# Slot count of the SBUF tag shared by the attention outputs and the odd-block FFN hidden tiles

A Trainium2 kernel in Tile, reviewed for correctness before it was run.

## The reference

~~~python
import numpy as np
import jax
import jax.numpy as jnp
def _softmax(x, axis=-1):
    return jax.nn.softmax(x, axis=axis)
def _gelu(x):
    return jax.nn.gelu(x, approximate=True)
def _silu(x):
    return jax.nn.silu(x)
def _sigmoid(x):
    return jax.nn.sigmoid(x)
def _layernorm(x, axis=-1, eps=1e-05):
    m = jnp.mean(x, axis=axis, keepdims=True)
    v = jnp.var(x, axis=axis, keepdims=True)
    return (x - m) / jnp.sqrt(v + eps)
def _scatter_add(tgt, idx, src, axis=0):
    return tgt.at[idx].add(src)
def _segment_sum(src, seg, n):
    return jax.ops.segment_sum(src, seg, n)
kernel_name = 'mk_seq_postln_d1_jaxref_r4_7253f3'
def setup_inputs(seed: int=0):
    np.random.seed(seed)
    _w = jnp.asarray
    def _L0_attn_setup():
        import jax, jax.numpy as jnp
        import numpy as np
        B, N, C, H = (4, 2048, 256, 16)
        D = C // H
        EPS = 1e-05
        key = jax.random.key(seed)
        ks = jax.random.split(key, 10)
        s = 1.0 / np.sqrt(C)
        return {'x': jax.random.normal(ks[0], (B, N, C), jnp.float32), 'Wq': jax.random.uniform(ks[1], (C, C), jnp.float32, -s, s), 'bq': jax.random.uniform(ks[2], (C,), jnp.float32, -s, s), 'Wk': jax.random.uniform(ks[3], (C, C), jnp.float32, -s, s), 'bk': jax.random.uniform(ks[4], (C,), jnp.float32, -s, s), 'Wv': jax.random.uniform(ks[5], (C, C), jnp.float32, -s, s), 'bv': jax.random.uniform(ks[6], (C,), jnp.float32, -s, s), 'Wo': jax.random.uniform(ks[7], (C, C), jnp.float32, -s, s), 'bo': jax.random.uniform(ks[8], (C,), jnp.float32, -s, s), 'ln_g': jnp.ones((C,), jnp.float32), 'ln_b': jnp.zeros((C,), jnp.float32)}
    _L0_attn_in = _L0_attn_setup()
    def _L0_ffn_setup():
        import jax, jax.numpy as jnp
        import numpy as np
        LN_EPS = 1e-05
        def layer_norm(x, g, b):
            mu = jnp.mean(x, axis=-1, keepdims=True)
            var = jnp.mean(jnp.square(x - mu), axis=-1, keepdims=True)
            return (x - mu) * jax.lax.rsqrt(var + LN_EPS) * g + b
        def ternary_quant(w):
            scale = 1.0 / jnp.clip(jnp.mean(jnp.abs(w)), 1e-05)
            wq = jnp.clip(jnp.round(w * scale), -1.0, 1.0) / scale
            return w + jax.lax.stop_gradient(wq - w)
        key = jax.random.key(seed)
        ks = jax.random.split(key, 3)
        dim, hidden = (256, 1024)
        B, S = (8, 256)
        x = jax.random.normal(ks[0], (B, S, dim), dtype=jnp.float32)
        w1 = jax.random.normal(ks[1], (hidden, dim), dtype=jnp.float32) * 0.02
        w2 = jax.random.normal(ks[2], (dim, hidden), dtype=jnp.float32) * 0.02
        return {'x': x, 'ln1_g': jnp.ones((dim,), jnp.float32), 'ln1_b': jnp.zeros((dim,), jnp.float32), 'w1': w1, 'b1': jnp.zeros((hidden,), jnp.float32), 'ln2_g': jnp.ones((hidden,), jnp.float32), 'ln2_b': jnp.zeros((hidden,), jnp.float32), 'w2': w2, 'b2': jnp.zeros((dim,), jnp.float32)}
    _L0_ffn_in = _L0_ffn_setup()
    _d = {'L0_attn_x': _L0_attn_in['x'], 'L0_attn_Wq': _L0_attn_in['Wq'], 'L0_attn_bq': _L0_attn_in['bq'], 'L0_attn_Wk': _L0_attn_in['Wk'], 'L0_attn_bk': _L0_attn_in['bk'], 'L0_attn_Wv': _L0_attn_in['Wv'], 'L0_attn_bv': _L0_attn_in['bv'], 'L0_attn_Wo': _L0_attn_in['Wo'], 'L0_attn_bo': _L0_attn_in['bo'], 'L0_attn_ln_g': _L0_attn_in['ln_g'], 'L0_attn_ln_b': _L0_attn_in['ln_b'], 'L0_ffn_ln1_g': _L0_ffn_in['ln1_g'], 'L0_ffn_ln1_b': _L0_ffn_in['ln1_b'], 'L0_ffn_w1': _L0_ffn_in['w1'], 'L0_ffn_b1': _L0_ffn_in['b1'], 'L0_ffn_ln2_g': _L0_ffn_in['ln2_g'], 'L0_ffn_ln2_b': _L0_ffn_in['ln2_b'], 'L0_ffn_w2': _L0_ffn_in['w2'], 'L0_ffn_b2': _L0_ffn_in['b2']}
    _x0 = _d['L0_attn_x']
    _d['L0_attn_x'] = jax.random.normal(jax.random.fold_in(jax.random.key(seed), 1), (8, 1024, 256), dtype=_x0.dtype)
    del _x0
    return _d
def reference(L0_attn_x, L0_attn_Wq, L0_attn_bq, L0_attn_Wk, L0_attn_bk, L0_attn_Wv, L0_attn_bv, L0_attn_Wo, L0_attn_bo, L0_attn_ln_g, L0_attn_ln_b, L0_ffn_ln1_g, L0_ffn_ln1_b, L0_ffn_w1, L0_ffn_b1, L0_ffn_ln2_g, L0_ffn_ln2_b, L0_ffn_w2, L0_ffn_b2):
    def _L0_attn_ref(x, Wq, bq, Wk, bk, Wv, bv, Wo, bo, ln_g, ln_b):
        import jax, jax.numpy as jnp
        import numpy as np
        B, N, C, H = (4, 2048, 256, 16)
        D = C // H
        EPS = 1e-05
        b, n, c = x.shape
        q = x @ Wq.T + bq
        k = x @ Wk.T + bk
        v = x @ Wv.T + bv
        split = lambda z: z.reshape(b, n, H, D).transpose(0, 2, 1, 3)
        q, k, v = (split(q), split(k), split(v))
        q = jax.nn.softmax(q, axis=-1)
        k = jax.nn.softmax(k, axis=-2)
        state = jnp.einsum('bhnd,bhne->bhde', k, v)
        out = jnp.einsum('bhnd,bhde->bhne', q, state)
        out = out.transpose(0, 2, 1, 3).reshape(b, n, c)
        mu = out.mean(-1, keepdims=True)
        var = out.var(-1, keepdims=True)
        out = (out - mu) * jax.lax.rsqrt(var + EPS) * ln_g + ln_b
        return out @ Wo.T + bo
    def _L0_ffn_ref(x, ln1_g, ln1_b, w1, b1, ln2_g, ln2_b, w2, b2):
        import jax, jax.numpy as jnp
        import numpy as np
        LN_EPS = 1e-05
        def layer_norm(x, g, b):
            mu = jnp.mean(x, axis=-1, keepdims=True)
            var = jnp.mean(jnp.square(x - mu), axis=-1, keepdims=True)
            return (x - mu) * jax.lax.rsqrt(var + LN_EPS) * g + b
        def ternary_quant(w):
            scale = 1.0 / jnp.clip(jnp.mean(jnp.abs(w)), 1e-05)
            wq = jnp.clip(jnp.round(w * scale), -1.0, 1.0) / scale
            return w + jax.lax.stop_gradient(wq - w)
        h = layer_norm(x, ln1_g, ln1_b)
        h = jnp.einsum('bsd,hd->bsh', h, ternary_quant(w1)) + b1
        h = jax.nn.gelu(h, approximate=False)
        h = layer_norm(h, ln2_g, ln2_b)
        out = jnp.einsum('bsh,dh->bsd', h, ternary_quant(w2)) + b2
        return out
    x = L0_attn_x
    x = _layernorm(x + _L0_attn_ref(x, L0_attn_Wq, L0_attn_bq, L0_attn_Wk, L0_attn_bk, L0_attn_Wv, L0_attn_bv, L0_attn_Wo, L0_attn_bo, L0_attn_ln_g, L0_attn_ln_b), axis=-1)
    x = _layernorm(x + _L0_ffn_ref(x, L0_ffn_ln1_g, L0_ffn_ln1_b, L0_ffn_w1, L0_ffn_b1, L0_ffn_ln2_g, L0_ffn_ln2_b, L0_ffn_w2, L0_ffn_b2), axis=-1)
    return x
_drawn_inputs = setup_inputs
def setup_inputs(seed=0):
    import zlib
    import numpy as np
    out = dict(_drawn_inputs(seed))
    spreads = {'L0_attn_ln_g': (1.0, 0.2),
     'L0_attn_ln_b': (0.0, 0.1),
     'L0_ffn_ln1_g': (1.0, 0.2),
     'L0_ffn_ln1_b': (0.0, 0.1),
     'L0_ffn_b1': (0.0, 0.1),
     'L0_ffn_ln2_g': (1.0, 0.2),
     'L0_ffn_ln2_b': (0.0, 0.1),
     'L0_ffn_b2': (0.0, 0.1)}
    factors = {'L0_attn_bq': 8.0, 'L0_attn_bk': 8.0}
    for name, (base, spread) in spreads.items():
        noise = np.random.default_rng([zlib.crc32(name.encode()), seed]).standard_normal(out[name].shape)
        drawn = base * np.exp(spread * noise) if base else spread * noise
        out[name] = jnp.asarray(drawn.astype(out[name].dtype))
    for name, factor in factors.items():
        out[name] = (out[name] * factor).astype(out[name].dtype)
    return out
~~~

## The kernel before

This version deadlocked:

~~~text
DeadlockException: Deadlock detected!
Tile h_1_2_3343 (needed by I-3351, InstActivation from kernel.py::516) is waiting for a slot of tag 'y' of pool 'big' (bufs=4); all of that tag's slots are held by h_1_0_3218, h_1_1_3274, y_14_3049, y_15_3201.
Tile pt2_4_3392 (needed by I-3393, InstMatmult from kernel.py::535) is waiting for a slot of tag 'tp' of pool 'ps' (bufs=2); all of that tag's slots are held by pt2_3_3353, pth_2_0_3384.
If the tiles on a line above must be live at the same time, raise bufs= for their tag or give some of them another tag.
  line 762, in kernel: with _tile.TileContext(nc) as tc:
~~~

~~~python
from contextlib import ExitStack
import concourse.bass as bass
import concourse.tile as tile
from concourse import mybir
from concourse.masks import make_identity
from concourse._compat import with_exitstack
F32 = mybir.dt.float32
I32 = mybir.dt.int32
F32R = mybir.dt.float32r
AF = mybir.ActivationFunctionType
ALU = mybir.AluOpType
AX = mybir.AxisListType
P = 128
EPS = 1e-5
ROUND = 12582912.0
RSQRT_SEED = float(0x5F3759DF)
@with_exitstack
def attn_ffn_postln_kernel(
    ctx: ExitStack,
    tc: tile.TileContext,
    x: bass.AP,
    wqkv: bass.AP,
    wo: bass.AP,
    w1: bass.AP,
    w2: bass.AP,
    rows: bass.AP,
    cols: bass.AP,
    out: bass.AP,
):
    nc = tc.nc
    B, N, C = x.shape
    HID = w1.shape[1]
    D = 16
    H = C // D
    KC = C // P
    HC = HID // P
    NT = N // P
    G = 4
    NB = NT // G
    TB = G * P
    const = ctx.enter_context(tc.tile_pool(name="const", bufs=1))
    xpool = ctx.enter_context(tc.tile_pool(name="xpool", bufs=1))
    small = ctx.enter_context(tc.tile_pool(name="small", bufs=4))
    big = ctx.enter_context(tc.tile_pool(name="big", bufs=1))
    ps = ctx.enter_context(tc.tile_pool(name="ps", bufs=2, space=bass.MemoryType.PSUM))
    wqkv_sb = const.tile([P, KC, 3 * C], F32, name="wqkv_sb")
    wo_sb = const.tile([P, KC, C], F32, name="wo_sb")
    t1 = const.tile([P, KC, HID], F32R, name="t1")
    t2 = const.tile([P, HC, C], F32R, name="t2")
    rows_sb = const.tile([P, 3, C], F32, name="rows_sb")
    cols_sb = const.tile([P, cols.shape[1]], F32, name="cols_sb")
    xs = [xpool.tile([P, NT, C], F32, tag=f"x{b}", name=f"x{b}") for b in range(B)]
    x0 = x[0].rearrange("(p t) c -> p t c", p=P)
    w3 = wqkv.rearrange("(k p) o -> p k o", p=P)
    bkv = const.tile([P, 2 * KC], F32, name="bkv")
    nc.sync.dma_start(xs[0][:, 0:G, :], x0[:, 0:G, :])
    nc.scalar.dma_start(wqkv_sb[:, :, C : 2 * C], w3[:, :, C : 2 * C])
    with nc.allow_non_contiguous_dma("two vectors of 256"):
        nc.gpsimd.dma_start(bkv, rows[C : 3 * C].rearrange("(i p) -> p i", p=P))
    nc.scalar.dma_start(wqkv_sb[:, :, 0:C], w3[:, :, 0:C])
    nc.gpsimd.dma_start(rows_sb[:, 0, :], rows[0:C].partition_broadcast(P))
    nc.sync.dma_start(xs[0][:, G:NT, :], x0[:, G:NT, :])
    nc.scalar.dma_start(cols_sb, cols)
    nc.scalar.dma_start(wo_sb, wo.rearrange("(k p) o -> p k o", p=P))
    nc.scalar.dma_start(wqkv_sb[:, :, 2 * C :], w3[:, :, 2 * C :])
    nc.gpsimd.dma_start(
        rows_sb[:, 1:3, :].rearrange("p a c -> p (a c)"),
        rows[3 * C : 5 * C].partition_broadcast(P),
    )
    for b in range(1, B):
        nc.sync.dma_start(xs[b], x[b].rearrange("(p t) c -> p t c", p=P))
    bq_b, bo_b, b2_b = rows_sb[:, 0, :], rows_sb[:, 1, :], rows_sb[:, 2, :]
    ln_g, ln_b = cols_sb[:, 0:2], cols_sb[:, 2:4]
    ln1_g, ln1_b = cols_sb[:, 4:6], cols_sb[:, 6:8]
    ln2_g, ln2_b = cols_sb[:, 8:16], cols_sb[:, 16:24]
    ident = const.tile([P, P], F32, name="ident")
    make_identity(nc, ident)
    ones = const.tile([P, P], F32, name="ones")
    nc.vector.memset(ones, 1.0)
    mask = const.tile([P, P], F32, name="mask")
    nc.gpsimd.memset(mask, 1.0)
    mask3 = mask.rearrange("p (h d) -> p h d", d=D)
    nc.gpsimd.affine_select(
        out=mask3, in_=mask3, compare_op=ALU.is_ge, fill=0.0, base=0,
        pattern=[[-D, P // D], [0, D]], channel_multiplier=1,
    )
    nc.gpsimd.affine_select(
        out=mask3, in_=mask3, compare_op=ALU.is_ge, fill=0.0, base=D - 1,
        pattern=[[D, P // D], [0, D]], channel_multiplier=-1,
    )
    def finish_all(steps):
        while True:
            try:
                next(steps)
            except StopIteration as end:
                return end.value
    def rsqrt(v, name):
        n = v.shape[1]
        y = small.tile([P, 2 * NT], F32, tag="ny", name=f"ny_{name}")[:, :n]
        t = small.tile([P, 2 * NT], F32, tag="nt", name=f"nt_{name}")[:, :n]
        yi = y.bitcast(I32)
        nc.vector.tensor_scalar(yi, v.bitcast(I32), 1, None, ALU.logical_shift_right)
        yield
        nc.vector.tensor_scalar(yi, yi, -1.0, RSQRT_SEED, ALU.mult, ALU.add)
        for step in range(3):
            yield
            nc.vector.tensor_tensor(t, y, y, ALU.mult)
            yield
            nc.vector.scalar_tensor_tensor(t, t, -0.5, v, ALU.mult, ALU.mult)
            yield
            nc.vector.scalar_tensor_tensor(y, t, 1.5, y, ALU.add, ALU.mult)
        return y
    gs1 = const.tile([P, KC], F32, name="gs1")
    inv2 = const.tile([P, 1], F32, name="inv2")
    brow = const.tile([P, HID], F32R, name="brow")
    ones_r = const.tile([P, P], F32R, name="ones_r")
    g2sum = const.tile([P, C], F32, name="g2sum")
    bout = const.tile([P, C], F32, name="bout")
    nc.vector.memset(ones_r.bitcast(F32), 1.0)
    def quantise(w, t_sb, inv, name):
        t_all = t_sb.rearrange("p a b -> p (a b)")
        n = t_all.shape[1]
        o = min(w.shape[1], 512)
        def pieces(what):
            for k in range(w.shape[0] // P):
                for c in range(0, w.shape[1], o):
                    piece = big.tile([P, TB], F32, tag="hA", bufs=4, name=f"{what}_{name}_{k}_{c}")
                    nc.sync.dma_start(piece[:, :o], w[k * P : (k + 1) * P, c : c + o])
                    yield k * w.shape[1] + c, piece[:, :o]
        def ahead(it):
            last = next(it)
            for piece in it:
                yield last
                last = piece
            yield last
        part = small.tile([P, 8], F32, tag="part", name=f"part_{name}")
        for i, piece in ahead(pieces("wm")):
            yield
            nc.vector.tensor_reduce(
                part[:, i // o : i // o + 1], piece, AX.X, ALU.add, apply_absolute_value=True
            )
        yield
        one = small.tile([P, 1], F32, tag="one", name=f"one_{name}")
        nc.vector.tensor_reduce(one, part[:, : n // o], AX.X, ALU.add)
        yield
        total = ps.tile([P, TB], F32, tag="tp", bufs=2, name=f"total_{name}")
        nc.tensor.matmul(total[:, 0:1], ones, one, start=True, stop=True)
        mean = small.tile([P, 1], F32, tag="mean", name=f"mean_{name}")
        nc.vector.tensor_scalar(mean, total[:, 0:1], 1.0 / (P * n), 1e-5, ALU.mult, ALU.max)
        scale = small.tile([P, 1], F32, tag="scale", name=f"scale_{name}")
        nc.vector.reciprocal(scale, mean)
        nc.vector.reciprocal(inv, scale)
        for i, piece in ahead(pieces("wq")):
            yield
            nc.vector.tensor_scalar(piece, piece, scale, 1.0, ALU.mult, ALU.min)
            nc.vector.tensor_scalar(piece, piece, -1.0, ROUND, ALU.max, ALU.add)
            nc.vector.tensor_scalar(t_all[:, i : i + o], piece, ROUND, None, ALU.subtract)
    def spread(made, cols, vec, name):
        if not made:
            made.append(big.tile([P, HC, P], F32, tag="h0", bufs=2, name=f"col_{name}"))
        for j in cols:
            nc.vector.tensor_scalar(made[0][:, j, :], ones, vec[:, j : j + 1], None, ALU.mult)
        return made[0]
    def prepare1():
        inv1 = const.tile([P, 1], F32, name="inv1")
        yield from quantise(w1, t1, inv1, "w1")
        nc.vector.tensor_scalar(gs1, ln1_g, inv1, None, ALU.mult)
        sel = const.tile([P, 1], F32, name="sel")
        nc.vector.tensor_tensor(sel, ident[:, 0:1], ident[:, 1:2], ALU.subtract)
        for j in range(0, HID, 512):
            yield
            b1_b = big.tile([P, TB], F32, tag="hA", bufs=4, name=f"b1_{j}")
            nc.sync.dma_start(
                b1_b, rows[5 * C + j : 5 * C + j + TB].partition_broadcast(P)
            )
            col = spread([], range(KC), ln1_b, f"1_{j}")
            yield
            pb = ps.tile([P, TB], F32, tag="tp", bufs=2, name=f"pb_{j}")
            for k in range(KC):
                nc.tensor.matmul(
                    pb, col[:, k, :], t1[:, k, j : j + 512].bitcast(F32),
                    start=(k == 0), stop=(k == KC - 1),
                )
            full = b1_b
            nc.vector.scalar_tensor_tensor(full, pb, inv1, b1_b, ALU.mult, ALU.add)
            yield
            hi = big.tile([P, TB], F32R, tag="hA", bufs=4, name=f"hi_{j}")
            nc.vector.tensor_copy(hi, full)
            nc.vector.tensor_scalar(full, full, ident[:, 1:2], None, ALU.mult)
            nc.vector.scalar_tensor_tensor(
                brow[:, j : j + 512], hi.bitcast(F32), sel, full, ALU.mult, ALU.add
            )
    def prepare2():
        yield from quantise(w2, t2, inv2, "w2")
        for i, vec in enumerate((ln2_g, ln2_b)):
            made = []
            for j in range(0, HC, 2):
                yield
                col = spread(made, (j, j + 1), vec, f"2_{i}")
            yield
            pg = ps.tile([P, TB], F32, tag="tp", bufs=2, name=f"ps2_{i}")
            for j in range(HC):
                nc.tensor.matmul(
                    pg[:, 0:C], col[:, j, :], t2[:, j, :].bitcast(F32),
                    start=(j == 0), stop=(j == HC - 1),
                )
            if i == 0:
                nc.vector.tensor_copy(g2sum, pg[:, 0:C])
            else:
                nc.vector.scalar_tensor_tensor(bout, pg[:, 0:C], inv2, b2_b, ALU.mult, ALU.add)
    rs2_all = const.tile([P, B * NT], F32, name="rs2_all")
    wo_c = const.tile([P, KC, C], F32, name="wo_c")
    crow = const.tile([P, C], F32, name="crow")
    def prepare0():
        yield
        col = spread([], range(KC), ln_b, "0")
        pc = ps.tile([P, TB], F32, tag="tp", bufs=2, name="ps_crow")
        for k in range(KC):
            nc.tensor.matmul(
                pc[:, 0:C], col[:, k, :], wo_sb[:, k, :], start=(k == 0), stop=(k == KC - 1)
            )
        nc.vector.tensor_tensor(crow, pc[:, 0:C], bo_b, ALU.add)
        yield
        pm = ps.tile([P, TB], F32, tag="tp", bufs=2, name="ps_mean")
        for k in range(KC):
            nc.vector.tensor_scalar(
                wo_c[:, k, :], wo_sb[:, k, :], ln_g[:, k : k + 1], None, ALU.mult
            )
            nc.tensor.matmul(
                pm[:, 0:C], ones, wo_c[:, k, :], start=(k == 0), stop=(k == KC - 1)
            )
        for k in range(KC):
            nc.vector.scalar_tensor_tensor(
                wo_c[:, k, :], pm[:, 0:C], -1.0 / C, wo_c[:, k, :], ALU.mult, ALU.add
            )
    order = ctx.enter_context(tc.manual_schedule())
    blocks = [(b, g) for b in range(B) for g in range(NB)]
    xT, q, qT, ekT, ek, pa = {}, {}, {}, {}, {}, {}
    mb, z, mx, a0, aT, sT, sm = {}, {}, {}, {}, {}, {}, {}
    ys, mvo = {}, {}
    def x_of(i):
        b, g = blocks[i]
        return xs[b][:, g * G : (g + 1) * G, :]
    def turned(dst, src, k, name):
        pt = ps.tile([P, TB], F32, tag="tp", bufs=2, name=name)
        for t in range(G):
            nc.tensor.transpose(pt[:, t * P : (t + 1) * P], src[:, t, k * P : (k + 1) * P], ident)
        nc.scalar.copy(dst, pt)
    def turn_x(i, k):
        if i >= len(blocks):
            return
        if k == 0:
            xT[i] = big.tile([P, KC, TB], F32, tag="xT", bufs=2, name=f"xT_{i}")
        turned(xT[i][:, k, :], x_of(i), k, f"ptx_{i}_{k}")
    def keys(i, c):
        b, g = blocks[i]
        if g == 0 and c == 0:
            mb[b] = small.tile([P, NB, KC], F32, tag="mb", name=f"mb_{b}")
            z[b] = small.tile([P, NB, KC], F32, tag="z", name=f"z_{b}")
        if c == 0:
            mx[i] = small.tile([P, KC], F32, tag="mx", name=f"mx_{i}")
            ekT[i] = []
        pk = ps.tile([P, TB], F32, tag="w", bufs=4, name=f"pk_{i}_{c}")
        for k in range(KC):
            nc.tensor.matmul(
                pk, wqkv_sb[:, k, C + c * P : C + (c + 1) * P], xT[i][:, k, :],
                start=(k == 0), stop=(k == KC - 1),
            )
        nc.vector.tensor_reduce(mx[i][:, c : c + 1], pk, AX.X, ALU.max)
        ekT[i].append(pk)
    def keys_exp(i):
        b, g = blocks[i]
        nb = small.tile([P, KC], F32, tag="nb", name=f"nb_{i}")
        nc.vector.tensor_tensor(mb[b][:, g, :], mx[i], bkv[:, 0:KC], ALU.add)
        more(1)
        nc.vector.tensor_tensor(nb, bkv[:, 0:KC], mb[b][:, g, :], ALU.subtract)
        dst = big.tile([P, KC, TB], F32, tag="ekT", name=f"ekT_{i}")
        for c in range(KC):
            nc.scalar.activation(
                dst[:, c, :], ekT[i][c], AF.Exp, bias=nb[:, c : c + 1],
                accum_out=z[b][:, g, c : c + 1],
            )
        ekT[i] = dst
    def turn_keys(i, t):
        if t == 0:
            ek[i] = big.tile([P, G, C], F32, tag="ek", name=f"ek_{i}")
        pt = ps.tile([P, TB], F32, tag="tp", bufs=2, name=f"pte_{i}_{t}")
        for n in range(2):
            for c in range(KC):
                nc.tensor.transpose(
                    pt[:, (n * KC + c) * P : (n * KC + c + 1) * P],
                    ekT[i][:, c, (t + n) * P : (t + n + 1) * P], ident,
                )
        nc.scalar.copy(ek[i][:, t : t + 2, :].rearrange("p t c -> p (t c)"), pt)
    def queries(i, t):
        if t == 0:
            q[i] = big.tile([P, G, C], F32, tag="q", bufs=2, name=f"q_{i}")
        pq = ps.tile([P, 2, C], F32, tag="w", bufs=4, name=f"pq_{i}_{t}")
        for n in range(2):
            for k in range(KC):
                nc.tensor.matmul(
                    pq[:, n, :], xT[i][:, k, (t + n) * P : (t + n + 1) * P],
                    wqkv_sb[:, k, 0:C], start=(k == 0), stop=(k == KC - 1),
                )
        nc.vector.tensor_tensor(
            q[i][:, t : t + 2, :], pq, bq_b.unsqueeze(1).to_broadcast([P, 2, C]), ALU.add
        )
    def heads(i):
        return q[i].rearrange("p t (h d) -> p (t h) d", d=D)
    def queries_max(i):
        qm = small.tile([P, G * H], F32, tag="qm", bufs=2, name=f"qm_{i}")
        nc.vector.tensor_reduce(qm, heads(i), AX.X, ALU.max)
        nc.gpsimd.tensor_tensor(
            heads(i), heads(i), qm.unsqueeze(2).to_broadcast([P, G * H, D]), ALU.subtract
        )
    def queries_exp(i):
        nc.scalar.activation(heads(i), heads(i), AF.Exp)
    def queries_sum(i):
        rq = small.tile([P, G * H], F32, tag="rq", bufs=2, name=f"rq_{i}")
        nc.vector.tensor_reduce(rq, heads(i), AX.X, ALU.add)
        more(1)
        nc.vector.reciprocal(rq, rq)
        nc.gpsimd.tensor_tensor(
            heads(i), heads(i), rq.unsqueeze(2).to_broadcast([P, G * H, D]), ALU.mult
        )
    def turn_queries(i, k):
        if not 0 <= i < len(blocks):
            return
        if k == 0:
            qT[i] = big.tile([P, KC, TB], F32, tag="qT", bufs=3, name=f"qT_{i}")
        turned(qT[i][:, k, :], q[i], k, f"ptq_{i}_{k}")
    def keys_x(i, c):
        if c == 0:
            pa[i] = ps.tile([P, KC, C], F32, tag="w", bufs=4, name=f"pa_{i}")
        for t in range(G):
            nc.tensor.matmul(
                pa[i][:, c, :], ek[i][:, t, c * P : (c + 1) * P], x_of(i)[:, t, :],
                start=(t == 0), stop=(t == G - 1),
            )
    def blocks_sum(b):
        m = small.tile([P, KC], F32, tag="m", name=f"m_{b}")
        nc.vector.tensor_tensor(m, mb[b][:, 0, :], mb[b][:, 1, :], ALU.max)
        e = small.tile([P, NB, KC], F32, tag="e", name=f"e_{b}")
        more(1)
        nc.vector.tensor_tensor(
            e, mb[b], m.unsqueeze(1).to_broadcast([P, NB, KC]), ALU.subtract
        )
        nc.scalar.activation(e, e, AF.Exp)
        return e, m
    def blocks_scale(b, e, m):
        nc.vector.tensor_tensor(z[b], z[b], e, ALU.mult)
        more(1)
        nc.vector.tensor_tensor(m, z[b][:, 0, :], z[b][:, 1, :], ALU.add)
        more(1)
        nc.vector.reciprocal(m, m)
        more(1)
        nc.vector.tensor_tensor(e, e, m.unsqueeze(1).to_broadcast([P, NB, KC]), ALU.mult)
        for c in range(KC):
            nc.scalar.activation(
                a0[b][:, c, :], a0[b][:, c, :], AF.Copy, scale=e[:, 0, c : c + 1]
            )
    def blocks_add(b, e):
        for c in range(KC):
            nc.vector.scalar_tensor_tensor(
                a0[b][:, c, :], pa[2 * b + 1][:, c, :], e[:, 1, c : c + 1], a0[b][:, c, :],
                ALU.mult, ALU.add,
            )
    def state_turn(b):
        pt = ps.tile([P, TB], F32, tag="tp", bufs=2, name=f"pta_{b}")
        for k in range(KC):
            for c in range(KC):
                nc.tensor.transpose(
                    pt[:, (k * KC + c) * P : (k * KC + c + 1) * P],
                    a0[b][:, c, k * P : (k + 1) * P], ident,
                )
        aT[b] = big.tile([P, KC, C], F32, tag="aT", name=f"aT_{b}")
        nc.scalar.copy(aT[b].rearrange("p k c -> p (k c)"), pt)
    def state_values(b):
        pst = ps.tile([P, TB], F32, tag="tp", bufs=2, name=f"pst_{b}")
        sT[b] = big.tile([P, KC, P], F32, tag="sT", name=f"sT_{b}")
        for c in range(KC):
            for k in range(KC):
                nc.tensor.matmul(
                    pst[:, c * P : (c + 1) * P],
                    wqkv_sb[:, k, 2 * C + c * P : 2 * C + (c + 1) * P],
                    aT[b][:, k, c * P : (c + 1) * P], start=(k == 0), stop=(k == KC - 1),
                )
        for c in range(KC):
            nc.vector.scalar_tensor_tensor(
                sT[b][:, c, :], pst[:, c * P : (c + 1) * P], bkv[:, KC + c : KC + c + 1],
                mask, ALU.add, ALU.mult,
            )
    def state_out(b, c):
        if c == 0:
            sm[b] = big.tile([P, KC, P + C], F32, tag="sm", name=f"sm_{b}")
        pm = ps.tile([P, TB], F32, tag="tp", bufs=2, name=f"psm_{b}_{c}")
        s0, m0 = (0, P) if c == 0 else (C, 0)
        nc.tensor.transpose(pm[:, s0 : s0 + P], sT[b][:, c, :], ident)
        nc.tensor.matmul(
            pm[:, m0 : m0 + C], sT[b][:, c, :], wo_c[:, c, :], start=True, stop=True
        )
        nc.scalar.copy(sm[b][:, c, :], pm[:, 0 : P + C])
    def attend(i, t):
        if not 0 <= i < len(blocks):
            return
        b, g = blocks[i]
        if g == 0 and t == 0:
            mvo[b] = small.tile([P, NT, 2], F32, tag="mvo", name=f"mvo_{b}")
        if t == 0:
            ys[i] = big.tile([P, G, C], F32, tag="y", bufs=4, name=f"y_{i}")
        po = ps.tile([P, TB], F32, tag="o", bufs=2, name=f"po_{i}_{t}")
        for c in range(KC):
            nc.tensor.matmul(
                po[:, c * P : c * P + P + C], qT[i][:, c, t * P : (t + 1) * P],
                sm[b][:, c, :], start=(c == 0), stop=(c == KC - 1), skip_group_check=True,
            )
        o = big.tile([P, KC, P], F32, tag="o", bufs=4, name=f"o_{i}_{t}")
        nc.scalar.copy(o, po.rearrange("p (i c) -> p i c", c=P)[:, 0:4:3, :])
        nc.scalar.copy(ys[i][:, t, :], po[:, P : P + C])
        st = small.tile([P, 6], F32, tag="sto", name=f"sto_{i}_{t}")
        def rest():
            nc.vector.bn_stats(st, o.rearrange("p i c -> p (i c)"))
            yield
            nc.vector.bn_aggr(mvo[b][:, g * G + t, :], st)
        soon.append(rest())
    def norm(b, tiles):
        xb, n = xs[b], len(tiles)
        lo, hi = tiles[0], tiles[-1] + 1
        v = small.tile([P, 2 * NT], F32, tag="nv", name=f"nvo_{b}_{lo}")[:, :n]
        nc.vector.tensor_scalar(v, mvo[b][:, lo:hi, 1], EPS, None, ALU.add)
        yield
        rs = yield from rsqrt(v, f"o_{b}_{lo}")
        yield
        mv = small.tile([P, NT, 2], F32, tag="mvy", name=f"mvy_{b}_{lo}")[:, :n, :]
        late = []
        for t in tiles:
            nc.vector.scalar_tensor_tensor(
                xb[:, t, :], ys[2 * b + t // G][:, t % G, :], rs[:, t - lo : t - lo + 1],
                xb[:, t, :], ALU.mult, ALU.add,
            )
            yield
            st = small.tile([P, 6], F32, tag="st", name=f"st_y_{b}_{t}")
            nc.vector.bn_stats(st, xb[:, t, :])
            yield
            nc.vector.bn_aggr(mv[:, t - lo, :], st)
            yield
        v = small.tile([P, 2 * NT], F32, tag="nv", name=f"nvy_{b}_{lo}")[:, : 2 * n]
        nc.vector.tensor_scalar(v[:, :n], mv[:, :, 1], EPS, None, ALU.add)
        yield
        nc.vector.tensor_scalar(v[:, n:], mv[:, :, 1], 1.0 + EPS, EPS * EPS, ALU.mult, ALU.add)
        yield
        rs = yield from rsqrt(v, f"y_{b}_{lo}")
        yield
        sh = small.tile([P, NT], F32, tag="shy", name=f"shy_{b}_{lo}")[:, :n]
        nc.vector.scalar_tensor_tensor(sh, mv[:, :, 0], -1.0, rs[:, :n], ALU.mult, ALU.mult)
        rs2 = rs2_all[:, b * NT + lo : b * NT + hi]
        yield
        nc.vector.tensor_tensor(rs2, rs[:, n:], rs[:, :n], ALU.mult)
        yield
        nc.vector.tensor_tensor(rs2, rs2, v[:, :n], ALU.mult)
        for t in tiles:
            yield
            nc.scalar.activation(
                xb[:, t, :], xb[:, t, :], AF.Identity,
                bias=sh[:, t - lo : t - lo + 1], scale=rs[:, t - lo : t - lo + 1],
            )
    SLOTS = len(blocks) * HC
    LEAD = HC + 3
    h0, hT, h, u, pf, mv, rs, sc, ms = {}, {}, {}, {}, {}, {}, {}, {}, {}
    def halves(hi, lo, src, gain):
        nc.scalar.activation(hi, src, AF.Copy, scale=gain)
        nc.vector.scalar_tensor_tensor(lo, src, gain, hi.bitcast(F32), ALU.mult, ALU.subtract)
    def enter(i):
        b, g = blocks[i]
        h0[i] = big.tile([P, G, C], F32, tag="h0", bufs=2, name=f"h0_{i}")
        rs2 = rs2_all[:, b * NT + g * G : b * NT + (g + 1) * G]
        nc.gpsimd.tensor_tensor(
            h0[i], x_of(i), rs2.unsqueeze(2).to_broadcast([P, G, C]), ALU.mult
        )
        nc.gpsimd.tensor_tensor(
            x_of(i), x_of(i), bout.unsqueeze(1).to_broadcast([P, G, C]), ALU.add
        )
    def turn_input(i, k):
        if k == 0:
            tag, bufs = ("xT", 2) if i % 2 == 0 else ("qT", 3)
            hT[i] = [
                big.tile([P, KC, TB], F32R, tag=tag, bufs=bufs, name=f"hT_{i}_{s}")
                for s in range(2)
            ]
        pt = ps.tile([P, TB], F32, tag="tp", bufs=2, name=f"pth_{i}_{k}")
        for t in range(G):
            nc.tensor.transpose(
                pt[:, t * P : (t + 1) * P], h0[i][:, t, k * P : (k + 1) * P], ident
            )
        halves(hT[i][0][:, k, :], hT[i][1][:, k, :], pt, gs1[:, k : k + 1])
    def hidden(m):
        i, t, half = m // HC, m % HC // 2, m % 2
        if half == 0:
            if t == 0:
                h[i] = []
                mv[i] = small.tile([P, 2 * G, 2], F32, tag="mvh", name=f"mvh_{i}")
                if i == 0:
                    nc.vector.memset(mv[i][:, :G, :], 1.0)
            tag = "hA" if i % 2 == 0 else "y"
            h[i].append(big.tile([P, HID], F32, tag=tag, bufs=4, name=f"h_{i}_{t}"))
            h[i, t] = small.tile([P, 2], F32, tag="total", name=f"total_{i}_{t}")
        cols_j = slice(half * 512, (half + 1) * 512)
        ph = ps.tile([P, TB], F32, tag="w", bufs=4, name=f"ph_{m}")
        for s in range(2):
            for k in range(KC):
                nc.tensor.matmul(
                    ph, hT[i][s][:, k, t * P : (t + 1) * P], t1[:, k, cols_j],
                    start=(s == 0 and k == 0), stop=False,
                )
        nc.tensor.matmul(ph, ones_r, brow[:, cols_j], start=False, stop=True)
        nc.scalar.activation(
            h[i][t][:, cols_j], ph, AF.Gelu, accum_out=h[i, t][:, half : half + 1]
        )
        if half == 1:
            nc.vector.tensor_scalar(
                mv[i][:, G + t, 0:1], h[i, t][:, 0:1], h[i, t][:, 1:2], -1.0 / HID,
                ALU.add, ALU.mult,
            )
    def squares(i, t):
        sq = big.tile([P, HID], F32, tag="sq", name=f"sq_{i}_{t}")
        nc.scalar.activation(
            sq, h[i][t], AF.Square, bias=mv[i][:, G + t, 0:1], accum_out=mv[i][:, G + t, 1:2]
        )
    def turn(s):
        i, j = s // HC, s % HC
        tag, bufs = (("q", 2), ("ekT", 1), ("q", 2), ("ek", 1))[s % 4]
        u[s] = big.tile([P, 2, TB], F32R, tag=tag, bufs=bufs, name=f"u_{s}")
        pt = ps.tile([P, TB], F32, tag="tp", bufs=2, name=f"pt2_{s}")
        for t in range(G):
            nc.tensor.transpose(
                pt[:, t * P : (t + 1) * P], h[i][t][:, j * P : (j + 1) * P], ident
            )
        halves(u[s][:, 0, :], u[s][:, 1, :], pt, ln2_g[:, j : j + 1])
    def product(s):
        i, j = s // HC, s % HC
        if j == 0:
            pf[i] = [
                ps.tile([P, 2, C], F32, tag="o", bufs=2, name=f"pf_{i}_{n}") for n in range(2)
            ]
        for t in range(G):
            for n in range(2):
                nc.tensor.matmul(
                    pf[i][t // 2][:, t % 2, :], u[s][:, n, t * P : (t + 1) * P], t2[:, j, :],
                    start=(j == 0 and t % 2 == 0 and n == 0),
                    stop=(j == HC - 1 and n == 1), skip_group_check=True,
                )
    def finish(i, mean, rs):
        b, g = blocks[i]
        sh = small.tile([P, G], F32, tag="sh", name=f"sh_{i}")
        nc.vector.scalar_tensor_tensor(sh, mean, -1.0, rs, ALU.mult, ALU.mult)
        for t in range(G):
            x_t = x_of(i)[:, t, :]
            nc.gpsimd.tensor_scalar(
                x_t, x_t, rs[:, t : t + 1], sh[:, t : t + 1], ALU.mult, ALU.add
            )
        nc.sync.dma_start(
            out[b].rearrange("(p t) c -> p t c", p=P)[:, g * G : (g + 1) * G, :], x_of(i)
        )
    def add_mean(i, t):
        x_t = x_of(i)[:, t, :]
        nc.vector.scalar_tensor_tensor(x_t, g2sum, ms[i][:, t : t + 1], x_t, ALU.mult, ALU.add)
    def result_stats(i, t):
        if i == len(blocks) - 1 and t == 0:
            mv[i + 1] = small.tile([P, 2 * G, 2], F32, tag="mvh", name=f"mvh_{i + 1}")
        st = small.tile([P, 6], F32, tag="st", name=f"st_f3_{i}_{t}")
        nc.vector.bn_stats(st, x_of(i)[:, t, :])
        nc.vector.bn_aggr(mv[i + 1][:, t, :], st)
    def norms(s):
        i, j = s // HC, s % HC
        if j in (0, 1) and i > 0:
            result_stats(i - 1, 2 * j)
            result_stats(i - 1, 2 * j + 1)
        if i == len(blocks):
            return
        if j == 2:
            v = small.tile([P, 2 * G], F32, tag="nv", name=f"nv_f_{i}")
            nc.vector.tensor_scalar(v[:, :G], mv[i][:, :G, 1], EPS, None, ALU.add)
            nc.vector.tensor_scalar(v[:, G:], mv[i][:, G:, 1], 1.0 / HID, EPS, ALU.mult, ALU.add)
            rs[i] = finish_all(rsqrt(v, f"f_{i}"))
        if j == 3:
            if i > 0:
                finish(i - 1, mv[i][:, :G, 0], rs[i][:, :G])
            sc[i] = small.tile([P, G], F32, tag="sc", name=f"sc_{i}")
            nc.vector.tensor_scalar(sc[i], rs[i][:, G:], inv2, None, ALU.mult)
            ms[i] = small.tile([P, G], F32, tag="ms", name=f"ms_{i}")
            nc.vector.tensor_tensor(ms[i], sc[i], mv[i][:, G:, 0], ALU.mult)
        if j in (4, 5):
            add_mean(i, 2 * j - 8)
            add_mean(i, 2 * j - 7)
    def outputs(i):
        for t in range(G):
            x_t = x_of(i)[:, t, :]
            nc.vector.scalar_tensor_tensor(
                x_t, pf[i][t // 2][:, t % 2, :], sc[i][:, t : t + 1], x_t, ALU.mult, ALU.add
            )
    def ffn_slots():
        enter(0)
        turn_input(0, 0)
        turn_input(0, 1)
        for s in range(-LEAD, SLOTS):
            yield
            m = s + LEAD
            if m < SLOTS:
                if m % HC == 0 and m // HC + 1 < len(blocks):
                    enter(m // HC + 1)
                hidden(m)
                if m % HC in (5, 6) and m // HC + 1 < len(blocks):
                    turn_input(m // HC + 1, m % HC - 5)
            if 0 <= s + 2 < SLOTS:
                turn(s + 2)
            if m % 2 == 0 and 2 <= m < SLOTS + 2:
                squares((m - 2) // HC, (m - 2) % HC // 2)
            if s >= 0:
                norms(s)
                product(s)
                if s % HC == HC - 1:
                    outputs(s // HC)
        norms(SLOTS)
        norms(SLOTS + 1)
        last = len(blocks) - 1
        v = small.tile([P, 2 * NT], F32, tag="nv", name="nv_last")[:, :G]
        nc.vector.tensor_scalar(v, mv[last + 1][:, :G, 1], EPS, None, ALU.add)
        finish(last, mv[last + 1][:, :G, 0], finish_all(rsqrt(v, "last")))
    def preparations():
        yield from prepare0()
        yield from prepare1()
        yield from prepare2()
    prep, soon, later, slots = preparations(), [], [], ffn_slots()
    def more(n):
        for _ in range(n):
            for queue in (soon, later):
                while queue and next(queue[0], soon) is soon:
                    queue.pop(0)
                if queue:
                    break
    def slot():
        if ffn:
            next(slots, None)
    turn_x(0, 0)
    turn_x(0, 1)
    for i in range(len(blocks) + NB):
        real, ffn = i < len(blocks), i >= len(blocks)
        b, g = i // NB, i % NB
        first = g == 0 and b > 0
        if first:
            blocks_add(b - 1, e)
        if real:
            keys(i, 0)
        more(3)
        turn_x(i + 1, 0)
        if first:
            state_turn(b - 1)
        slot()
        if real:
            keys(i, 1)
            keys_exp(i)
        more(3)
        if first:
            state_values(b - 1)
        slot()
        if real:
            queries(i, 0)
        next(prep, None)
        more(3)
        turn_x(i + 1, 1)
        if g == 1 and real:
            e, m = blocks_sum(b)
        if first:
            state_out(b - 1, 0)
            slot()
            state_out(b - 1, 1)
        else:
            attend(i - NB, 0)
        more(4)
        slot()
        if real:
            queries(i, 2)
            more(1)
            queries_max(i)
        if first:
            attend(i - NB, 0)
        more(4)
        if real:
            turn_keys(i, 0)
        if g == 1 and real:
            blocks_scale(b, e, m)
        attend(i - NB, 1)
        next(prep, None)
        more(4)
        slot()
        if real:
            turn_keys(i, 2)
        turn_queries(i - 1, 0)
        attend(i - NB, 2)
        more(4)
        slot()
        if real:
            queries_exp(i)
            keys_x(i, 0)
        next(prep, None)
        more(4)
        turn_queries(i - 1, 1)
        if real:
            queries_sum(i)
        attend(i - NB, 3)
        more(4)
        slot()
        if real:
            keys_x(i, 1)
            if g == 0:
                a0[b] = big.tile([P, KC, C], F32, tag="a0", bufs=2, name=f"a0_{b}")
                nc.scalar.copy(a0[b], pa[i])
            nc.gpsimd.tensor_tensor(
                x_of(i), x_of(i), crow.unsqueeze(1).to_broadcast([P, G, C]), ALU.add
            )
        more(4)
        if i > 0:
            next(prep, None)
        if b == B:
            later.append(norm(B - 1, range(g * G, (g + 1) * G)))
        elif g == 1 and b > 0:
            later.append(norm(b - 1, range(NT)))
        if i == len(blocks) - 1:
            for _ in prep:
                pass
    for _ in slots:
        more(4)
    more(1000)
_OUT_SHAPE = (8, 1024, 256)
def kernel(**inputs):
    import numpy as _np
    import concourse.bacc as _bacc
    import concourse.tile as _tile
    from concourse import mybir as _mybir
    from concourse.bass_utils import run_bass_kernel_spmd as _run
    a = {name: _np.asarray(v) for name, v in inputs.items()}
    at = {name[len("L0_attn_"):]: v for name, v in a.items() if name.startswith("L0_attn_")}
    ff = {name[len("L0_ffn_"):]: v for name, v in a.items() if name.startswith("L0_ffn_")}
    laid = {
        "x": at["x"],
        "wqkv": _np.concatenate([at["Wq"].T, at["Wk"].T, at["Wv"].T], axis=1),
        "wo": at["Wo"].T,
        "w1": ff["w1"].T,
        "w2": ff["w2"].T,
        "rows": _np.concatenate([at["bq"], at["bk"], at["bv"], at["bo"], ff["b2"], ff["b1"]]),
        "cols": _np.concatenate(
            [at["ln_g"], at["ln_b"], ff["ln1_g"], ff["ln1_b"], ff["ln2_g"], ff["ln2_b"]]
        ).reshape(-1, 128).T,
    }
    nc = _bacc.Bacc("TRN2", target_bir_lowering=False, num_devices=1)
    arrays, args = {}, []
    for name, v in laid.items():
        v = _np.ascontiguousarray(v)
        arrays[f"in_{name}_dram"] = v
        args.append(nc.dram_tensor(f"in_{name}_dram", v.shape, _mybir.dt.from_np(v.dtype), kind="ExternalInput").ap())
    args.append(nc.dram_tensor("out_0_dram", _OUT_SHAPE, _mybir.dt.float32, kind="ExternalOutput").ap())
    with _tile.TileContext(nc) as tc:
        attn_ffn_postln_kernel(tc, *args)
    r = _run(nc, [arrays], core_ids=[0])
    return r.results[0]["out_0_dram"]
~~~

## The change

The kernel runs linear attention, a post-LayerNorm, a ternary-weight FFN and a second post-LayerNorm over 16 blocks, with FFN slots interleaved into the tail of the attention loop. Odd FFN blocks keep their four hidden tiles in tag `y`, which also holds the attention outputs `ys` until the deferred `norm` generators consume them. The change raises `y` from four slots to six. That lets `y_14`, `y_15` and all of `h_1_0` to `h_1_3` be live together, so the FFN can start before the last batch is normalised.

~~~diff
--- before.py
+++ after.py
@@ -406,9 +406,9 @@
         b, g = blocks[i]
         if g == 0 and t == 0:
             mvo[b] = small.tile([P, NT, 2], F32, tag="mvo", name=f"mvo_{b}")
         if t == 0:
-            ys[i] = big.tile([P, G, C], F32, tag="y", bufs=4, name=f"y_{i}")
+            ys[i] = big.tile([P, G, C], F32, tag="y", bufs=6, name=f"y_{i}")
         po = ps.tile([P, TB], F32, tag="o", bufs=2, name=f"po_{i}_{t}")
         for c in range(KC):
             nc.tensor.matmul(
                 po[:, c * P : c * P + P + C], qT[i][:, c, t * P : (t + 1) * P],
@@ -500,10 +500,10 @@
                 h[i] = []
                 mv[i] = small.tile([P, 2 * G, 2], F32, tag="mvh", name=f"mvh_{i}")
                 if i == 0:
                     nc.vector.memset(mv[i][:, :G, :], 1.0)
-            tag = "hA" if i % 2 == 0 else "y"
-            h[i].append(big.tile([P, HID], F32, tag=tag, bufs=4, name=f"h_{i}_{t}"))
+            tag, bufs = ("hA", 4) if i % 2 == 0 else ("y", 6)
+            h[i].append(big.tile([P, HID], F32, tag=tag, bufs=bufs, name=f"h_{i}_{t}"))
             h[i, t] = small.tile([P, 2], F32, tag="total", name=f"total_{i}_{t}")
         cols_j = slice(half * 512, (half + 1) * 512)
         ph = ps.tile([P, TB], F32, tag="w", bufs=4, name=f"ph_{m}")
         for s in range(2):
~~~

## The check

The check is the build for the chip, then a run in the instruction-level simulator with its race detector on. The run must end, and the outputs must be finite and agree with the reference within bounds. The ways it can end:

A. it passes
B. a data race: two accesses to the same memory (SBUF, PSUM or DRAM) that nothing orders, a PSUM bank conflict among them
C. a semaphore race: a wait that different increments can meet, or an increment or clear that is not ordered with a wait and can change what the wait sees
D. deadlock or hang: instructions wait on each other for ever, whether the build finds the cycle, the simulator stops, or the run times out
E. NaN or inf turns up in an output or on the way
F. wrong values: finite, but they differ from the reference by more than the check allows
G. a read of memory that was never written or still holds another tile's data, or an access out of bounds
H. the build refuses the kernel: no space, an operand or instruction that the hardware rules do not allow, or a check of the builder such as low-precision accumulation
I. the chip stops the program with an error

## The review, before the run

**Does six break the reported cycle?** Iteration 16 calls `slot()` seven times and iteration 17 six times. The first call only primes the generator, so the main loop runs bodies m=0..11. The first trailing slot is m=12, which writes `h_1_2`. At that point `norm(7, 0..3)` has barely begun and `norm(7, 4..7)` has not, so `y_14` and `y_15` are live. Peak demand is 4 + 2 = 6, so the cycle is closed.

**Later requests on `y`.** The next is `h_3_0` at m=24. `y_14` has been freed by then, after twelve `more(4)` calls. The `h_1` tiles go after `turn(15)` in the same body, which PE can reach without ACT. No new wait appears.

**`hA` at m=16.** `h_2_0` is written while `turn(7)` still has to read `h_0_*`. PE reaches those transposes while ACT waits, because the `tp` slots were drained by earlier `halves`. The old report shows PE running ahead of a blocked ACT in this way. Safe.

**Other shared tags.**
- `qT` (3 slots): `hT_1` takes two at m=5, after `attend(14, 3)`. Safe.
- `xT`: `hT_2` is written at m=13, and the last `hT_0` reader is m=7. Safe.
- `q`, `ekT`, `ek`: the first `u` comes at m=9, after their last attention readers. Safe.

**PSUM.** `tp` 2 + `w` 4 + `o` 2 = 8 banks. `po` and `pf` set start only on the first matmul of a bank, so the other columns find clear bits and overwrite. Safe.

**Numerics and initialisation.** The hi/lo float32r splits, `brow` in rows 0 and 1, the `mv[0]` memset and the `rs2` formula are consistent and untouched.

**SBUF space.** This is the one resource the change spends. Bytes per partition, slots rounded to 32:
- `const`: `wqkv_sb` 6144, `wo_sb` 2048, `t1` 8192, `t2` 8192, `rows_sb` 3072, `brow` 4096, `wo_c` 2048. `g2sum`, `bout` and `crow` add 3072, the four 128-wide tiles 2048, `rs2_all` 256, `cols_sb` 96, and five tiny tiles 160. Sum 39424.
- `xpool`: 8 × 8192 = 65536.
- `small`: 25 tags, mostly four slots of 32 or 64, with `qm` and `rq` 512 each. Sum 4736.
- `big`, in units of 4096: `hA` 4, `h0` 2, `xT` 2, `ekT` 1, `ek` 1, `q` 2, `qT` 3, `y` 6, `o` 1, `sq` 1, `a0` 1. That is 24 units, 98304. `aT` 2048, `sT` 1024 and `sm` 3072 bring it to 104448.

The total is 214144 bytes, 209.1 KiB. The Trainium skill's SBUF page gives 224 KiB active on trn2, less 16 KiB of DMA-descriptor scratch, so about 208 KiB (212992) is usable. The kernel issues DMAs from `nc.gpsimd`, so that scratch is in use.

Before the change the total was 205952, leaving 7040 bytes. Two more 4096-byte slots cost 8192, an overrun of about 1152 bytes. Five slots would have fitted. Nothing was shrunk to pay for the sixth: `sq`, `o`, `a0` and `qT` are as before.

The doubt lies in the exact limit and rounding. With no rounding of the tiny tiles the sum is about 212850, at the very edge of 208 KiB. With rounding per slot it is over. Any constants the builder reserves make it tighter still.

**Least trusted place:** `tag="y", bufs=6` in `attend`, with its twin in `hidden`, against the SBUF budget.

Chances: A 21%, B 1%, C 0.5%, D 7%, E 1%, F 3%, G 1%, H 65%, I 0.5%.

Forecast: H.

## The result

The version was refused by the build.

~~~text
ValueError: Not enough space for pool "big" with 102 kb per partition, max_allocated=0 in MemoryType.SB. There was 100.71875 kb per partition left
  Pool allocated at kernel.py:44
  line 763, in kernel: attn_ffn_postln_kernel(tc, *args)
~~~

## The repair

A later version passed the same check. Against the failing version:

~~~diff
--- before.py
+++ after.py
@@ -407,7 +407,7 @@
         if g == 0 and t == 0:
             mvo[b] = small.tile([P, NT, 2], F32, tag="mvo", name=f"mvo_{b}")
         if t == 0:
-            ys[i] = big.tile([P, G, C], F32, tag="y", bufs=6, name=f"y_{i}")
+            ys[i] = big.tile([P, G, C], F32, tag="y", bufs=5, name=f"y_{i}")
         po = ps.tile([P, TB], F32, tag="o", bufs=2, name=f"po_{i}_{t}")
         for c in range(KC):
             nc.tensor.matmul(
@@ -501,7 +501,7 @@
                 mv[i] = small.tile([P, 2 * G, 2], F32, tag="mvh", name=f"mvh_{i}")
                 if i == 0:
                     nc.vector.memset(mv[i][:, :G, :], 1.0)
-            tag, bufs = ("hA", 4) if i % 2 == 0 else ("y", 6)
+            tag, bufs = ("hA", 4) if i % 2 == 0 else ("y", 5)
             h[i].append(big.tile([P, HID], F32, tag=tag, bufs=bufs, name=f"h_{i}_{t}"))
             h[i, t] = small.tile([P, 2], F32, tag="total", name=f"total_{i}_{t}")
         cols_j = slice(half * 512, (half + 1) * 512)
@@ -729,7 +729,7 @@
             for _ in prep:
                 pass
     for _ in slots:
-        more(4)
+        more(12)
     more(1000)
 _OUT_SHAPE = (8, 1024, 256)
 def kernel(**inputs):
~~~

## Which parts matter

Each of these was run through the same check:

- only the part of the repair at lines 410 to 410 (from `ys[i] = big.tile([P, G, C], F32, tag="y", bufs=6, name=f"y_{i}")`) of the failing version: was refused by the build ("AssertionError: In a pool, same tags must have the same bufs, align_bytes and offset, but bufs 6 != 5 or align_bytes 32 != 32 or offset None != None for y /   line 680, in attn_ffn_postln_kernel: slot() /   line 643, in slot: next(slots, None)")
- only the part of the repair at lines 504 to 504 (from `tag, bufs = ("hA", 4) if i % 2 == 0 else ("y", 6)`) of the failing version: was refused by the build ("AssertionError: In a pool, same tags must have the same bufs, align_bytes and offset, but bufs 5 != 6 or align_bytes 32 != 32 or offset None != None for y /   line 680, in attn_ffn_postln_kernel: slot() /   line 643, in slot: next(slots, None)")
- only the part of the repair at lines 732 to 732 (from `more(4)`) of the failing version: was refused by the build, as before
- the repair without its part at lines 410 to 410 (from `ys[i] = big.tile([P, G, C], F32, tag="y", bufs=6, name=f"y_{i}")`) of the failing version: was refused by the build ("AssertionError: In a pool, same tags must have the same bufs, align_bytes and offset, but bufs 5 != 6 or align_bytes 32 != 32 or offset None != None for y /   line 680, in attn_ffn_postln_kernel: slot() /   line 643, in slot: next(slots, None)")
- the repair without its part at lines 504 to 504 (from `tag, bufs = ("hA", 4) if i % 2 == 0 else ("y", 6)`) of the failing version: was refused by the build ("AssertionError: In a pool, same tags must have the same bufs, align_bytes and offset, but bufs 6 != 5 or align_bytes 32 != 32 or offset None != None for y /   line 680, in attn_ffn_postln_kernel: slot() /   line 643, in slot: next(slots, None)")
- the repair without its part at lines 732 to 732 (from `more(4)`) of the failing version: deadlocked ("DeadlockException: Deadlock detected! / Tile h_1_3_3429 (needed by I-3437, InstActivation from kernel.py::516) is waiting for a slot of tag 'y' of pool 'big' (bufs=5); all of that tag's slots are held by h_1_0_3218, h_1_1_3274, h_1_2_3343, y_14_3049, y_15_3201. / Tile pt2_6_3481 (needed by I-3482, InstMatmult from kernel.py::535) is waiting for a slot of tag 'tp' of pool 'ps' (bufs=2); all of that tag's slots are held by pt2_5_3446, pth_2_1_3438.")

## Why

**The fault.** Two lines put six slots under one tag of pool `big`: `tag="y", bufs=6` in `attend` and `("hA", 4) if i % 2 == 0 else ("y", 6)` in `hidden`. Both tiles hold 4096 bytes per partition: `[P, G, C]` is 4 × 256 float32 and `[P, HID]` is 1024 float32. The change therefore adds 8192 bytes and shrinks nothing else.

**The arithmetic.** The 4096-byte slots of `big` are `hA` 4, `h0` 2, `xT` 2, `ekT` 1, `ek` 1, `q` 2, `qT` 3, `y` 6, and `sq` 1. The two 2048-byte `a0` slots and the four 1024-byte `o` slots make one more each, so there are 24 units, or 98304 bytes. With `aT` 2048, `sT` 1024 and `sm` 3072 the pool is 104448 bytes, exactly the tool's 102 kb.

The tool had 100.71875 kb left, which is 103136 bytes. The pool is 1312 bytes too large. With four slots it needed 96256 bytes and fitted. With five it needs 100352 bytes and leaves 2784.

**What removes the refusal.** Both `bufs` lines must change together. Changing either one alone, or leaving either one out, is refused because tiles of one tag must have the same `bufs`. The pair without line 732 is no longer refused for space. It reaches the deadlock check and fails there. That cures the space fault rather than hiding it.

**What line 732 does.** Alone, `more(12)` is refused as before, so it has nothing to do with space. It is needed because five slots with `more(4)` deadlock at `h_1_3`.

Counted from the code, the main loop runs slot bodies m=0 to 11, and the trailing loop starts at m=12. At the end of iteration 17, `norm(7, 0..3)` has run 7 steps. Its four reads of `y_14` are in steps 13, 16, 19 and 22. `h_1_3` is requested in m=14, after two trailing `more` calls:

- With `more(4)`, 7 + 8 = 15 steps have been issued, so three reads of `y_14` still lie later in the code than `h_1_3`.
- With `more(12)`, 7 + 24 = 31 steps have been issued, so all four reads precede it, and `y_14`'s slot can pass to `h_1_3`.

In the deadlock, the Gelu that writes `h_1_3` comes first in code order. Next comes `turn_input(2, 1)`, whose vector half of `halves` reads `hi`, written by a scalar-engine instruction behind that Gelu. The remaining `norm` reads of `y_14` and `y_15` come after that on the vector engine. The Gelu waits for the slots, and the reads that would free them wait behind work that needs the scalar engine. `pt2_6` waiting for a `tp` slot is a consequence.

By the same count, four slots with `more(12)` would still lack a slot for `h_1_2`, which is written in m=12 before any trailing `more` call. Not run.

**Not settled.** Summing the other pools with 32-byte slots gives 109696 bytes. Under a 208 KiB limit that would leave 103296, which is 160 more than the tool reports. What holds those 160 bytes is not shown. No run shows whether six slots would have been free of deadlock had there been room.

## On a chip

The build refused the kernel, so no program exists to do harm on a chip. By the Trainium skill's SBUF page a trn2 partition has 224 KiB active, with 16 KiB set aside for DMA descriptors; the request exceeds what remains, though not the physical memory. What would follow from placing the pool over that set-aside is shown by nothing here.

## The review in hindsight

The forecast H was right, and for the right reason. The deciding step was the itemised SBUF sum. Its total for `big`, 104448 bytes, equals the tool's 102 kb exactly, and "Nothing was shrunk to pay for the sixth" names the cause.

The sum missed the real limit by 160 bytes: it foresaw an overrun of "about 1152 bytes" where the tool's figures give 1312. The review allowed for this with "Any constants the builder reserves make it tighter still". Rounding to 32 bytes, which it listed as a doubt, agrees with the `align_bytes 32` in the tool's later messages.

"Five slots would have fitted" is true for space, as the run without line 732 confirms. It is not a working repair by itself. The review's own count, peak demand of six against five slots, already warned that the deadlock could return at `h_1_3` unless `norm` was drained sooner.

## What to carry to other kernels

When a deadlock over slots is answered by raising `bufs=`, multiply the added slots by the largest tile of the tag and compare that with the SBUF left over all pools. Here 8192 extra bytes exceeded the room by 1312. If the full peak does not fit, issue the readers that free the old tiles earlier in the code (still after the writes they read), as `more(12)` does, so that fewer tiles are live at once, and let the build check the new count for deadlock. Change `bufs` at every `tile()` call of a shared tag, since the build refuses a mismatch.
